# Smaller zero buffer, with table clears and the final table load split into throttled pieces and the SP queue reordered

A Trainium2 kernel in raw Bass, reviewed for correctness before it was run.

## The reference

~~~python
import numpy as np
import jax
import jax.numpy as jnp
def _softmax(x, axis=-1):
    return jax.nn.softmax(x, axis=axis)
def _gelu(x):
    return jax.nn.gelu(x, approximate=True)
def _silu(x):
    return jax.nn.silu(x)
def _sigmoid(x):
    return jax.nn.sigmoid(x)
def _layernorm(x, axis=-1, eps=1e-05):
    m = jnp.mean(x, axis=axis, keepdims=True)
    v = jnp.var(x, axis=axis, keepdims=True)
    return (x - m) / jnp.sqrt(v + eps)
def _scatter_add(tgt, idx, src, axis=0):
    return tgt.at[idx].add(src)
def _segment_sum(src, seg, n):
    return jax.ops.segment_sum(src, seg, n)
kernel_name = 'mk_gnn_preln_d1_gnn_r8_34202f'
def setup_inputs(seed: int=0):
    np.random.seed(seed)
    _w = jnp.asarray
    def _rec_inputs():
        import jax
        import jax.numpy as jnp
        _gk = jax.random.key(seed)
        x = -0.000202 + 1 * jax.random.normal(jax.random.fold_in(_gk, 1), (6250, 128), jnp.float32)
        _s = jax.random.randint(jax.random.fold_in(_gk, 2), (100000,), 0, 6250, jnp.int32)
        _d = jax.random.randint(jax.random.fold_in(_gk, 3), (100000,), 0, 6250, jnp.int32)
        _loop = jnp.arange(6250, dtype=jnp.int32)
        src = jnp.concatenate([_s, _d, _loop])
        dst = jnp.concatenate([_d, _s, _loop])
        _o = jnp.argsort(dst, stable=True)
        src = src[_o]
        dst = dst[_o]
        edge_attr_32 = 0.000103221 + 1.00003 * jax.random.normal(jax.random.fold_in(_gk, 12), (206250, 32), jnp.float32)
        edge_weight = jax.random.uniform(jax.random.fold_in(_gk, 13), (206250,), jnp.float32, 0.0, 1)
        return (x, src, dst, edge_attr_32, edge_weight)
    x, src, dst, edge_attr_32, edge_weight = _rec_inputs()
    def _L0_gnn_setup():
        import jax, jax.numpy as jnp
        import numpy as np
        N_NODES = 6250
        N_EDGES = 200000
        IN_CH = 128
        EDGE_DIM = 32
        OUT_CH = 128
        key = jax.random.key(seed)
        ks = jax.random.split(key, 6)
        x = jax.random.normal(ks[0], (N_NODES, IN_CH), dtype=jnp.float32)
        row = jax.random.randint(ks[1], (N_EDGES,), 0, N_NODES, dtype=jnp.int32)
        col = jax.random.randint(ks[2], (N_EDGES,), 0, N_NODES, dtype=jnp.int32)
        norm = jax.random.uniform(ks[3], (N_EDGES,), dtype=jnp.float32)
        edge_attr = jax.random.normal(ks[4], (N_EDGES, EDGE_DIM), dtype=jnp.float32)
        fan = IN_CH + EDGE_DIM + OUT_CH
        std = jnp.sqrt(6.0 / fan)
        W = jax.random.uniform(ks[5], (IN_CH + EDGE_DIM, OUT_CH), dtype=jnp.float32, minval=-std, maxval=std)
        b = jnp.zeros((OUT_CH,), dtype=jnp.float32)
        return {'x': x, 'row': row, 'col': col, 'norm': norm, 'edge_attr': edge_attr, 'W': W, 'b': b}
    _L0_gnn_all = _L0_gnn_setup()
    _L0_gnn_in = {k: v for k, v in _L0_gnn_all.items() if k in ('W', 'b')}
    del _L0_gnn_all
    return {'x': x, 'src': src, 'dst': dst, 'edge_attr_32': edge_attr_32, 'edge_weight': edge_weight, 'L0_gnn_W': _L0_gnn_in['W'], 'L0_gnn_b': _L0_gnn_in['b']}
def reference(x, src, dst, edge_attr_32, edge_weight, L0_gnn_W, L0_gnn_b):
    import jax
    import jax.numpy as jnp
    def _L0_gnn_ref(x, row, col, norm, edge_attr, W, b):
        import jax, jax.numpy as jnp
        import numpy as np
        N_NODES = 6250
        N_EDGES = 200000
        IN_CH = 128
        EDGE_DIM = 32
        OUT_CH = 128
        msg_x = norm[:, None] * x[col]
        agg = jax.ops.segment_sum(msg_x, row, num_segments=N_NODES)
        msg_e = norm[:, None] * edge_attr
        agg_e = jax.ops.segment_sum(msg_e, row, num_segments=N_NODES)
        out = jnp.concatenate([agg, agg_e], axis=1)
        return out @ W + b
    h = jnp.maximum(_layernorm(x, axis=-1), 0.0)
    x = x + _L0_gnn_ref(h, src, dst, edge_weight, edge_attr_32, L0_gnn_W, L0_gnn_b)
    return x
_drawn_inputs = setup_inputs
def setup_inputs(seed=0):
    import zlib
    import numpy as np
    out = dict(_drawn_inputs(seed))
    spreads = {'L0_gnn_b': (0.0, 0.541)}
    factors = {}
    for name, (base, spread) in spreads.items():
        noise = np.random.default_rng([zlib.crc32(name.encode()), seed]).standard_normal(out[name].shape)
        drawn = base * np.exp(spread * noise) if base else spread * noise
        out[name] = jnp.asarray(drawn.astype(out[name].dtype))
    for name, factor in factors.items():
        out[name] = (out[name] * factor).astype(out[name].dtype)
    return out
~~~

## The kernel before

This version passed the check below.

~~~python
from contextlib import ExitStack
import concourse.bass as bass
from concourse import mybir
ALU = mybir.AluOpType
ACT = mybir.ActivationFunctionType
AX = mybir.AxisListType
F32 = mybir.dt.float32
BF16 = mybir.dt.bfloat16
I32 = mybir.dt.int32
P = 128
TRIPLE = 3
CHUNKS = 12
TRIPLES = CHUNKS // TRIPLE
GROUP = CHUNKS * P
SLOTS = 3
TURN = SLOTS * TRIPLES
TABLES = 4
ROWS_RING = 6
LAG = 2
START = 8
NEVER = 8192
def gnn_kernel(nc, x, src, dst, edge_attr, edge_weight, W, b, out):
    N, F = x.shape
    E, D = edge_attr.shape
    WIN = P - D - 1
    ONE = WIN
    NG = -(-E // (GROUP * SLOTS)) * SLOTS
    TURNS = NG // SLOTS
    FULL = (NG - 1) * GROUP
    SHORT = -(-(E - FULL) // P)
    SPAN = SHORT * P
    PAD = FULL + SPAN - E
    NT = -(-N // P)
    NF = N // P
    NR = N - NF * P
    QUAD = 4
    QUADS = -(-NT // QUAD)
    WINDOWS = -(-N // WIN)
    G_ROWS = (NT + 1) * P
    G_ALL = -(-(N + WINDOWS * WIN) // P) * P
    C1 = F + 1
    assert F == P and D == 32 and 0 < SHORT <= CHUNKS and SPAN <= E and TURNS > 2
    assert CHUNKS * SLOTS % TABLES == 0 and TURN % ROWS_RING == 0
    tables = [nc.dram_tensor(f"table{r}", (N, F), F32).ap() for r in range(TABLES)]
    g_dram = nc.dram_tensor("g_rows", (G_ALL, F), F32).ap()
    w_last = nc.dram_tensor("weights_of_last_group", (SPAN,), F32).ap()
    hl_dram = nc.dram_tensor("src_high_low", (2, FULL + SPAN), BF16).ap()
    ends_dram = nc.dram_tensor("group_ends", (2, 2 * NG), I32).ap()
    ctx = ExitStack()
    with ctx:
        def sb(name, shape, dt):
            return ctx.enter_context(nc.sbuf_tensor(name, shape, dt))
        def bank(name):
            return ctx.enter_context(nc.psum_tensor(name, [P, 512], F32))
        def sem(name):
            return ctx.enter_context(nc.semaphore(name))
        cuts = [0, 4, 16, 32, NF]
        STEP = 6
        parts = [(t, min(t + STEP, NF), P) for t in range(0, NF, STEP)] + [(NF, NF + 1, NR)]
        ident = sb("ident", [P, P], F32)
        ones2 = sb("ones2", [2, P], BF16)
        slot_no = sb("slot_no", [P, WIN], I32)
        slot_nof = sb("slot_nof", [P, WIN], F32)
        power_i = sb("power_i", [P, 1], I32)
        power = power_i[:].bitcast(F32)
        limit = sb("limit", [P, 1], F32)
        part_no = sb("part_no", [P, 1], I32)
        one_row = sb("one_row", [P, 1], F32)
        ramp_i = sb("ramp_i", [1, WINDOWS], I32)
        live = sb("live", [P, 1], F32)
        x_sb = sb("x_sb", [P, NT, F], F32)
        xb_sb = sb("xb_sb", [P, NT, F], F32)
        b_sb = sb("b_sb", [P, F], F32)
        wx_sb = sb("wx_sb", [F, F], F32)
        stats = sb("stats", [P, NT, 6], F32)
        mv = sb("mv", [P, NT, 2], F32)
        minus_mean = sb("minus_mean", [P, NT], F32)
        var_eps = sb("var_eps", [P, NT], F32)
        sigma = sb("sigma", [P, NT], F32)
        rstd = sb("rstd", [P, NT], F32)
        h_sb = sb("h_sb", [P, NT, F], F32)
        hT_sb = sb("hT_sb", [P, 2, QUAD, P], F32)
        g_sb = sb("g_sb", [P, NT + 1, F], F32)
        zeros = sb("zeros", [P, N // 2], F32)
        SRC_ROW = (FULL + SPAN) // P
        src_all = sb("src_all", [P, SRC_ROW], I32)
        high_i = sb("high_i", [P, SRC_ROW], I32)
        high = sb("high", [P, SRC_ROW], BF16)
        low = sb("low", [P, SRC_ROW], BF16)
        HALF = GROUP // 2
        DP = 2 * NG // 3
        dst_all = sb("dst_all", [DP, 3, HALF], I32)
        ends = sb("ends", [DP, 2, 3], I32)
        ends_row = sb("ends_row", [1, 2, NG, 2], I32)
        ends_bc = sb("ends_bc", [P, NG, 2], I32)
        row_min = sb("row_min", [1, NG], I32)
        row_max = sb("row_max", [1, NG], I32)
        row_span = sb("row_span", [1, NG], I32)
        widest = sb("widest", [1, 1], F32)
        wider = sb("wider", [1, WINDOWS], F32)
        wider_n = sb("wider_n", [1, 1], F32)
        more_i = sb("more_i", [1, 1], I32)
        win_base = sb("win_base", [P, NG], F32)
        ea_sb = sb("ea_sb", [P, SLOTS, CHUNKS, D], F32)
        src_sb = sb("src_sb", [P, SLOTS, CHUNKS], I32)
        dst_sb = sb("dst_sb", [P, SLOTS, CHUNKS], I32)
        w_sb = sb("w_sb", [P, SLOTS, CHUNKS], F32)
        hl_sb = sb("hl_sb", [2, SLOTS, GROUP], BF16)
        G_sb = sb("G_sb", [P, SLOTS, C1], F32)
        q_sb = sb("q_sb", [P, SLOTS, CHUNKS], F32)
        X_sb = sb("X_sb", [P, SLOTS, CHUNKS, P], F32)
        S_sb = sb("S_sb", [P, 2, TRIPLE, P], F32)
        M_sb = sb("M_sb", [P, 2, TRIPLE, P], F32)
        rows_sb = sb("rows_sb", [P, ROWS_RING, TRIPLE, C1], F32)
        later = sb("later", [P, ROWS_RING, TRIPLE], F32)
        index = sb("index", [P, ROWS_RING, TRIPLE], I32)
        bc_ps = [bank(f"bc_ps{i}") for i in range(2)]
        M_ps = [bank(f"M_ps{i}") for i in range(2)]
        Y_ps = [bank(f"Y_ps{i}") for i in range(2)]
        g_ps = M_ps + Y_ps
        G_BANKS = len(g_ps)
        x_in = [sem(f"x_in{i}") for i in range(4)]
        wx_in = sem("wx_in")
        we_in = sem("we_in")
        b_in = sem("b_in")
        dst_in = sem("dst_in")
        src_in = sem("src_in")
        zeros_set = sem("zeros_set")
        const_set = sem("const_set")
        g_slots_set = sem("g_slots_set")
        x_tail_set = sem("x_tail_set")
        ends_set = sem("ends_set")
        ends_out = sem("ends_out")
        ends_in = sem("ends_in")
        chain = sem("chain")
        passes_set = sem("passes_set")
        high_i_set = sem("high_i_set")
        high_set = sem("high_set")
        low_set = sem("low_set")
        hl_out = sem("hl_out")
        w_out = sem("w_out")
        x_bias_set = sem("x_bias_set")
        slots_set = sem("slots_set")
        table_set = [sem(f"table_set{r}") for r in range(TABLES)]
        mean_set = sem("mean_set")
        var_set = sem("var_set")
        h_set = sem("h_set")
        sigma_set = sem("sigma_set")
        hT_ready = sem("hT_ready")
        hT_set = sem("hT_set")
        g_ready = sem("g_ready")
        g_set = sem("g_set")
        g_out = sem("g_out")
        past_out = sem("past_out")
        edges_in = [sem(f"edges_in{s}") for s in range(SLOTS)]
        window_in = [sem(f"window_in{s}") for s in range(SLOTS)]
        slot_taken = sem("slot_taken")
        q_set = sem("q_set")
        same_row = sem("same_row")
        same_set = sem("same_set")
        M_ready = sem("M_ready")
        M_set = sem("M_set")
        Y_ready = sem("Y_ready")
        rows_set = sem("rows_set")
        later_set = sem("later_set")
        index_set = sem("index_set")
        sent = sem("sent")
        table_done = [sem(f"table_done{r}") for r in range(TABLES)]
        live_cleared = sem("live_cleared")
        windows_moved = sem("windows_moved")
        pass_begun = sem("pass_begun")
        tables_over = sem("tables_over")
        last_in = sem("last_in")
        sum_in = [sem(f"sum_in{i}") for i in range(len(parts))]
        sum_set = sem("sum_set")
        sum_chain = sem("sum_chain")
        sum_out = sem("sum_out")
        CONSTS = 6
        ALL_CONSTS = CONSTS + 2
        def part_of(t):
            return max(i for i in range(4) if cuts[i] <= t)
        def done(t):
            return t + 1 + START
        def adds(r, kind, c=SLOTS * CHUNKS):
            ring = TABLES if kind == "middle" else TABLES - 1
            if kind == "last":
                c = min(c, (SLOTS - 1) * CHUNKS + SHORT)
            return len(range(r, c, ring)) if r < ring else 0
        def added(r, p, i, kind, c):
            a_pass = (TURNS - 1) * adds(r, "middle") + adds(r, "last")
            if kind == "first":
                return adds(r, kind, c)
            return p * a_pass + i * adds(r, "middle") + (adds(r, "first") - adds(r, "middle") + adds(r, kind, c))
        def all_turns(eng, turn, after_first=None, before_more=None, next_pass=None):
            eng.wait_ge(passes_set, 1)
            more = eng.value_load(more_i[0:1, 0:1], min_val=0, max_val=WINDOWS - 1)
            turn(0, 0, 0, "first")
            if after_first:
                after_first()
            with eng.Fori(1, TURNS - 1) as i:
                turn(0, i, i, "middle")
            with eng.If(more > 0):
                if before_more:
                    before_more()
                with eng.Fori(0, more) as p:
                    turn(p, p * TURNS + (TURNS - 1), TURNS - 1, "last")
                    if next_pass:
                        next_pass(p + 1)
                    with eng.Fori(0, TURNS - 1) as i:
                        turn(p + 1, p * TURNS + i + TURNS, i, "middle")
            turn(more, more * TURNS + (TURNS - 1), TURNS - 1, "last")
            return more
        block = ctx.enter_context(nc.Block())
        def rows_of(a, t0, t1):
            return a[t0 * P:t1 * P, :].rearrange("(t p) f -> p t f", p=P)
        acc_in = [h_sb, xb_sb, g_sb, x_sb]
        LAST = TABLES - 1
        def load_part(sp, r, part, loaded):
            t0, t1, np_ = part
            to = acc_in[r][0:np_, t0:t1, :]
            if np_ == P:
                sp.dma_start(to, rows_of(tables[r], t0, t1)).then_inc(loaded, 16)
            else:
                sp.dma_start(to[:, 0, :], tables[r][NF * P:N, :]).then_inc(loaded, 16)
        def clear_table(eng, r, half):
            flat = tables[r].rearrange("n f -> (n f)").rearrange("(p h c) -> h p c", p=P, h=2)
            eng.dma_start(flat[half], zeros[:]).then_inc(table_set[r], 16)
        @block.sync
        def _(sp):
            for i in range(4):
                sp.dma_start(x_sb[:, cuts[i]:cuts[i + 1], :], rows_of(x, cuts[i], cuts[i + 1])).then_inc(x_in[i], 16)
                if i == 0:
                    sp.dma_start(wx_sb[:], W[0:F, :]).then_inc(wx_in, 16)
            sp.wait_ge(x_tail_set, 1)
            sp.dma_start(x_sb[0:NR, NF, :], x[NF * P:N, :]).then_inc(x_in[3], 16)
            sp.wait_ge(g_slots_set, 1)
            for s in range(SLOTS):
                sp.dma_start(G_sb[WIN + 1:P, s, 0:F], W[F:F + D, :]).then_inc(we_in, 16)
            sp.wait_ge(zeros_set, 1)
            clear_table(sp, 1, 0)
            sp.wait_ge(ends_set, 1)
            for a in range(2):
                sp.dma_start(ends_dram[a, :].rearrange("(p s) -> p s", s=3), ends[:, a, :]).then_inc(ends_out, 16)
            sp.wait_ge(ends_out, 32)
            sp.dma_start(ends_row[:].rearrange("o a g h -> o (a g h)"), ends_dram.rearrange("a g -> (a g)")[None, :]).then_inc(ends_in, 16)
            sp.dma_start(ends_bc[:].rearrange("p g h -> p (g h)"), ends_dram[0, :].partition_broadcast(P)).then_inc(ends_in, 16)
            clear_table(sp, 1, 1)
            def store_g(i):
                t0, t1 = cuts[i], cuts[i + 1] if i < 3 else NT + 1
                sp.wait_ge(g_set, min(-(-t1 // QUAD), QUADS))
                sp.dma_start(rows_of(g_dram, t0, t1), g_sb[:, t0:t1, :]).then_inc(g_out, 16)
            store_g(0)
            store_g(1)
            sp.wait_ge(high_set, 1)
            sp.wait_ge(low_set, 1)
            for r, part in enumerate((high, low)):
                sp.dma_start(hl_dram[r, :].rearrange("(p c) -> p c", p=P), part[:]).then_inc(hl_out, 16)
            clear_table(sp, 2, 0)
            sp.wait_ge(x_bias_set, 1)
            sp.dma_start(rows_of(tables[0], 0, NF), xb_sb[:, 0:NF, :]).then_inc(table_set[0], 16)
            sp.dma_start(tables[0][NF * P:N, :], xb_sb[0:NR, NF, :]).then_inc(table_set[0], 16)
            store_g(2)
            clear_table(sp, 2, 1)
            store_g(3)
            def load_edges(s, group, short):
                k = SHORT if short else CHUNKS
                e0 = E - SPAN if short else group * GROUP
                sp.dma_start(hl_sb[:, s, :].rearrange("r (p k) -> r p k", k=CHUNKS)[:, :, 0:k] if short else hl_sb[:, s, :],
                             hl_dram[:, FULL:FULL + SPAN].rearrange("r (p k) -> r p k", k=k) if short
                             else hl_dram[:, bass.ds(e0, GROUP)]).then_inc(edges_in[s], 16)
                for to, of in ((src_sb, src), (dst_sb, dst), (w_sb, edge_weight)):
                    some = w_last[:] if short and of is edge_weight else of[bass.ds(e0, k * P)]
                    sp.dma_start(to[:, s, 0:k], some.rearrange("(p k) -> p k", p=P)).then_inc(edges_in[s], 16)
                sp.dma_start(ea_sb[:, s, 0:k, :], edge_attr[bass.ds(e0, k * P), :].rearrange("(p k) d -> p k d", p=P)).then_inc(edges_in[s], 16)
            def load_window(s, group, p):
                base = sp.value_load(row_min[0:1, bass.ds(group, 1)], min_val=0, max_val=N - 1)
                sp.dma_start(G_sb[0:WIN, s, 0:F], g_dram[bass.ds(base + p * WIN, WIN), :]).then_inc(window_in[s], 16)
            def turn(p, n, i, kind):
                if kind == "first":
                    sp.wait_ge(hl_out, 32)
                    sp.wait_ge(w_out, 32)
                    for s in range(SLOTS):
                        load_edges(s, s, False)
                    sp.wait_ge(g_out, 64)
                    for s in range(SLOTS):
                        load_window(s, s, 0)
                    return
                for s in range(SLOTS):
                    group = i * SLOTS + s
                    sp.wait_ge(index_set, done(n * TURN - TURN + s * TRIPLES + TRIPLES - 1))
                    sp.sem_inc(slot_taken, 1)
                    load_edges(s, group, kind == "last" and s == SLOTS - 1)
                    load_window(s, group, p)
            def after_first():
                for half in range(2):
                    clear_table(sp, LAST, half)
            def clear_past_end():
                most = zeros.shape[1] // F
                cut = [*range(G_ROWS, G_ALL, most * P), G_ALL]
                for a0, a1 in zip(cut, cut[1:]):
                    sp.dma_start(g_dram[a0:a1, :].rearrange("(p c) f -> p (c f)", p=P), zeros[:, 0:(a1 - a0) // P * F]).then_inc(past_out, 16)
                sp.wait_ge(past_out, 16 * (len(cut) - 1))
            more = all_turns(sp, turn, after_first, clear_past_end)
            for r in (LAST, *range(LAST)):
                sp.wait_ge(table_done[r], added(r, more, TURNS - 1, "last", SLOTS * CHUNKS) * 16)
                sp.sem_inc(tables_over, 1)
                if r == LAST:
                    for part in ((0, NF, P), parts[-1]):
                        load_part(sp, r, part, last_in)
            for part, loaded in zip(parts, sum_in):
                for r in range(LAST):
                    load_part(sp, r, part, loaded)
        @block.scalar
        def _(act):
            flat = dst_all[:].rearrange("p s c -> p (s c)")
            row = 3 * HALF
            most = 80
            act.dma_start(b_sb[:], b.partition_broadcast(P)).then_inc(b_in, 16)
            act.dma_start(flat[0:most, :], dst[0:most * row].rearrange("(p c) -> p c", c=row)).then_inc(dst_in, 16)
            act.dma_start(flat[most:DP - 1, :], dst[most * row:(DP - 1) * row].rearrange("(p c) -> p c", c=row)).then_inc(dst_in, 16)
            act.dma_start(flat[DP - 1:DP, 0:HALF], dst[None, (DP - 1) * row:FULL]).then_inc(dst_in, 16)
            act.dma_start(flat[DP - 1:DP, HALF:row], dst[None, E - GROUP:E]).then_inc(dst_in, 16)
            row = SRC_ROW
            most = 112
            act.dma_start(src_all[0:most, :], src[0:most * row].rearrange("(p c) -> p c", c=row)).then_inc(src_in, 16)
            act.dma_start(src_all[most:P - 1, :], src[most * row:(P - 1) * row].rearrange("(p c) -> p c", c=row)).then_inc(src_in, 16)
            act.dma_start(src_all[P - 1:P, 0:row - SPAN], src[None, (P - 1) * row:FULL]).then_inc(src_in, 16)
            act.dma_start(src_all[P - 1:P, row - SPAN:row], src[None, E - SPAN:E]).then_inc(src_in, 16)
            act.dma_start(w_last[None, PAD:SPAN], edge_weight[None, FULL:E]).then_inc(w_out, 16)
            act.wait_ge(zeros_set, 1)
            act.dma_start(w_last[None, 0:PAD], zeros[0:1, 0:PAD]).then_inc(w_out, 16)
            def make_h(q):
                t0, t1 = q * QUAD, min(q * QUAD + QUAD, NT)
                act.wait_ge(mean_set, part_of(t0) + 1)
                for t in range(t0, t1):
                    last = act.activation(h_sb[:, t, :], x_sb[:, t, :], ACT.Relu, bias=minus_mean[:, t:t + 1])
                last.then_inc(h_set, 1)
            def copy_hT(q):
                n = min(QUAD, NT - q * QUAD)
                act.wait_ge(hT_ready, q + 1)
                if q >= 2:
                    act.wait_ge(g_ready, q - 1)
                act.copy(hT_sb[:, q % 2, 0:n, :], bc_ps[q % 2][:, 0:n * P].rearrange("p (t c) -> p t c", c=P)).then_inc(hT_set, 1)
            for q in range(QUADS):
                if q == G_BANKS:
                    act.wait_ge(var_set, 1)
                    act.sqrt(sigma[:], var_eps[:]).then_inc(sigma_set, 1)
                if q == QUADS // 2:
                    act.wait_ge(high_i_set, 1)
                    act.copy(high[:], high_i[:]).then_inc(high_set, 1)
                make_h(q)
                if q >= 1:
                    copy_hT(q - 1)
            copy_hT(QUADS - 1)
            act.sem_inc(M_set, START)
            act.sem_inc(rows_set, START)
            def copy_M(t, u):
                act.wait_ge(M_ready, done(t))
                act.wait_ge(Y_ready, done(t - 2))
                act.copy(M_sb[:, u % 2].rearrange("p k c -> p (k c)"), M_ps[u % 2][:, 0:TRIPLE * P]).then_inc(M_set, 1)
            def copy_rows(t, u):
                act.wait_ge(Y_ready, done(t))
                act.wait_ge(sent, done(t - ROWS_RING + 2))
                act.copy(rows_sb[:, u % ROWS_RING].rearrange("p k c -> p (k c)"), Y_ps[u % 2][:, 0:TRIPLE * C1]).then_inc(rows_set, 1)
            def turn(p, n, i, kind):
                for u in range(TURN):
                    t = n * TURN + u
                    copy_M(t, u)
                    if not (kind == "first" and u == 0):
                        copy_rows(t - 1, (u - 1) % TURN)
            more = all_turns(act, turn)
            copy_rows(more * (TURNS * TURN) + (TURNS * TURN - 1), TURN - 1)
            for i, (t0, t1, np_) in enumerate(parts):
                act.wait_ge(sum_set, i + 1)
                of = acc_in[LAST][0:np_, t0:t1, :]
                if np_ == P:
                    act.dma_start(rows_of(out, t0, t1), of).then_inc(sum_out, 16)
                else:
                    act.dma_start(out[NF * P:N, :], of[:, 0, :]).then_inc(sum_out, 16)
            act.wait_ge(sum_out, 16 * len(parts))
        @block.gpsimd
        def _(pool):
            pool.memset(x_sb[:, NF, :], 0.0).then_inc(x_tail_set, 1)
            pool.memset(ident[:], 0.0).then_inc(const_set, 1)
            pool.iota(slot_no[:], [[1, WIN]], base=0, channel_multiplier=0).then_inc(const_set, 1)
            pool.iota(power_i[:], [[1, 1]], base=(127 + 63) << 23, channel_multiplier=-(1 << 23)).then_inc(const_set, 1)
            pool.iota(part_no[:], [[1, 1]], base=0, channel_multiplier=1).then_inc(const_set, 1)
            pool.iota(ramp_i[:], [[WIN, WINDOWS]], base=WIN, channel_multiplier=0).then_inc(const_set, 1)
            pool.memset(live[:], 1.0).then_inc(const_set, 1)
            pool.memset(G_sb[:], 0.0).then_inc(g_slots_set, 1)
            pool.wait_ge(const_set, CONSTS)
            pool.affine_select(out=ident[:], in_=ident[:], compare_op=ALU.not_equal, fill=1.0, base=0, pattern=[[-1, P]], channel_multiplier=1).then_inc(const_set, 1)
            pool.memset(ones2[:], 1.0).then_inc(const_set, 1)
            pool.memset(zeros[:], 0.0).then_inc(zeros_set, 1)
            pool.memset(g_sb[:, NT, :], 0.0).then_inc(g_slots_set, 1)
            pool.wait_ge(b_in, 16)
            for i in range(4):
                pool.wait_ge(x_in[i], 16 + 16 * (i == 3))
                t0, t1 = cuts[i], cuts[i + 1] + (i == 3)
                last = pool.tensor_tensor(xb_sb[:, t0:t1, :], x_sb[:, t0:t1, :], b_sb[:].unsqueeze(1).to_broadcast([P, t1 - t0, F]), ALU.add)
            last.then_inc(x_bias_set, 1)
            pool.sem_inc(sent, START)
            bound = pool.alloc_register("last_row")
            def turn(p, n, i, kind):
                for u in range(TURN):
                    t = n * TURN + u
                    for k in range(TRIPLE):
                        c = u * TRIPLE + k
                        if kind == "last" and c >= (SLOTS - 1) * CHUNKS + SHORT:
                            break
                        r = c % (TABLES if kind == "middle" else LAST)
                        if kind == "first" and c < LAST:
                            pool.wait_ge(table_set[r], 32)
                        else:
                            pool.wait_ge(table_done[r], added(r, p, i, kind, c) * 16)
                        if k == 0:
                            pool.wait_ge(index_set, done(t))
                        over = k == TRIPLE - 1 or (kind == "last" and c == (SLOTS - 1) * CHUNKS + SHORT - 1)
                        pool.reg_alu(bound, pool.zero_reg, N - 1, ALU.add)
                        pool.indirect_dma_start(
                            tables[r], bass.IndirectOffsetOnAxis(index[:, u % ROWS_RING, k:k + 1], 0),
                            rows_sb[:, u % ROWS_RING, k, 0:F], None, bounds_check=bound, oob_is_err=False,
                            compute_op=ALU.add, engine_sem=sent if over else None).then_inc(table_done[r], 16)
            def after_first():
                pool.wait_ge(table_set[LAST], 32)
            def next_pass(p):
                missing = (CHUNKS - SHORT) // TRIPLE
                pool.wait_ge(sent, done(p * (TURNS * TURN) - 1 - missing))
                pool.sem_inc(sent, missing)
            all_turns(pool, turn, after_first, next_pass=next_pass)
        @block.vector
        def _(dve):
            steps_done = [0]
            def small(ins):
                steps_done[0] += 1
                ins.then_inc(chain, 1)
                dve.wait_ge(chain, steps_done[0])
            dve.wait_ge(const_set, CONSTS)
            dve.tensor_copy(slot_nof[:], slot_no[:])
            dve.tensor_scalar(limit[:], power, 2.5, None, ALU.mult)
            small(dve.tensor_scalar(one_row[:], part_no[:], float(ONE), None, ALU.is_equal))
            dve.wait_ge(g_slots_set, 1)
            dve.tensor_copy(X_sb[:, :, :, ONE].rearrange("p s k -> p (s k)"), power.to_broadcast([P, SLOTS * CHUNKS]))
            dve.tensor_copy(G_sb[:, :, F], one_row[:].to_broadcast([P, SLOTS])).then_inc(slots_set, 1)
            for i in range(4):
                dve.wait_ge(x_in[i], 16 + 16 * (i == 3))
                tiles = range(cuts[i], cuts[i + 1] + (i == 3))
                for t in tiles:
                    last = dve.bn_stats(stats[:, t, :], x_sb[:, t, :])
                small(last)
                for t in tiles:
                    last = dve.bn_aggr(mv[:, t, :], stats[:, t, :])
                small(last)
                dve.tensor_scalar(minus_mean[:, tiles[0]:tiles[-1] + 1], mv[:, tiles[0]:tiles[-1] + 1, 0], -1.0, None, ALU.mult).then_inc(mean_set, 1)
            dve.tensor_scalar(var_eps[:], mv[:, :, 1], 1e-5, None, ALU.add).then_inc(var_set, 1)
            def least_and_greatest():
                dve.wait_ge(dst_in, 64)
                dve.tensor_reduce(ends[:, 0, :], dst_all[:], AX.X, ALU.min)
                dve.tensor_reduce(ends[:, 1, :], dst_all[:], AX.X, ALU.max).then_inc(ends_set, 1)
            def high_and_low():
                dve.wait_ge(src_in, 64)
                dve.tensor_scalar(high_i[:], src_all[:], -P, None, ALU.bitwise_and).then_inc(high_i_set, 1)
                dve.wait_ge(high_i_set, 1)
                dve.tensor_tensor(low[:], src_all[:], high_i[:], ALU.subtract).then_inc(low_set, 1)
            def scale_g(q):
                n = min(QUAD, NT - q * QUAD)
                t0 = q * QUAD
                dve.wait_ge(g_ready, q + 1)
                dve.tensor_tensor(g_sb[:, t0:t0 + n, :], g_ps[q % G_BANKS][:, 0:n * P].rearrange("p (t c) -> p t c", c=P),
                                  rstd[:, t0:t0 + n].unsqueeze(2).to_broadcast([P, n, F]), ALU.mult).then_inc(g_set, 1)
            high_and_low()
            dve.wait_ge(sigma_set, 1)
            small(dve.reciprocal(rstd[:], sigma[:]))
            for q in range(QUADS):
                if q == G_BANKS:
                    least_and_greatest()
                scale_g(q)
            dve.wait_ge(ends_in, 32)
            dve.tensor_tensor(row_min[:], ends_row[:, 0, :, 0], ends_row[:, 0, :, 1], ALU.min)
            small(dve.tensor_tensor(row_max[:], ends_row[:, 1, :, 0], ends_row[:, 1, :, 1], ALU.max))
            dve.tensor_tensor(win_base[:], ends_bc[:, :, 0], ends_bc[:, :, 1], ALU.min)
            small(dve.tensor_tensor(row_span[:], row_max[:], row_min[:], ALU.subtract))
            small(dve.tensor_reduce(widest[:], row_span[:], AX.X, ALU.max))
            small(dve.tensor_scalar(wider[:], ramp_i[:], widest[:, 0:1], None, ALU.is_le))
            small(dve.tensor_reduce(wider_n[:], wider[:], AX.X, ALU.add))
            dve.tensor_copy(more_i[:], wider_n[:]).then_inc(passes_set, 1)
            dve.sem_inc(same_set, START)
            dve.sem_inc(index_set, START)
            dve.sem_inc(later_set, START)
            def prepare(p, i, n, s):
                group = i * SLOTS + s
                whole = n * SLOTS + s
                dve.wait_ge(edges_in[s], (n + 1) * (5 * 16))
                dve.tensor_scalar(q_sb[:, s, :], dst_sb[:, s, :], win_base[:, bass.ds(group, 1)], None, ALU.subtract).then_inc(q_set, 1)
                dve.scalar_tensor_tensor(X_sb[:, s, :, WIN + 1:P], ea_sb[:, s, :, :], live[:, 0:1],
                                         w_sb[:, s, :].unsqueeze(2).to_broadcast([P, CHUNKS, D]), ALU.mult, ALU.mult)
                dve.wait_ge(q_set, whole + 1)
            def make_X_S(t, u):
                s, v = u // TRIPLES, u % TRIPLES
                for k in range(TRIPLE * v, TRIPLE * v + TRIPLE):
                    dve.tensor_scalar(X_sb[:, s, k, 0:WIN], slot_nof[:], q_sb[:, s, k:k + 1], w_sb[:, s, k:k + 1], ALU.is_equal, ALU.mult)
                dve.wait_ge(same_row, done(t))
                dve.wait_ge(M_ready, done(t - 2))
                dve.tensor_tensor(S_sb[:, u % 2], bc_ps[u % 2][:, 0:TRIPLE * P].rearrange("p (k c) -> p k c", c=P),
                                  src_sb[:, s, TRIPLE * v:TRIPLE * v + TRIPLE].unsqueeze(2).to_broadcast([P, TRIPLE, P]),
                                  ALU.is_equal).then_inc(same_set, 1)
            def make_index(t, u):
                s, v = u // TRIPLES, u % TRIPLES
                o = u % ROWS_RING
                dve.wait_ge(rows_set, done(t))
                dve.tensor_scalar(later[:, o, :], rows_sb[:, o, :, F], limit[:, 0:1], float(NEVER), ALU.is_gt, ALU.mult).then_inc(later_set, 1)
                dve.wait_ge(later_set, done(t))
                dve.tensor_tensor(index[:, o, :], later[:, o, :], src_sb[:, s, TRIPLE * v:TRIPLE * v + TRIPLE], ALU.add).then_inc(index_set, 1)
            def turn(p, n, i, kind):
                for u in range(TURN):
                    t = n * TURN + u
                    if u % TRIPLES == 0:
                        prepare(p, i, n, u // TRIPLES)
                    make_X_S(t, u)
                    if not (kind == "first" and u < LAG):
                        make_index(t - LAG, (u - LAG) % TURN)
            def next_pass(p):
                dve.memset(live[:], 0.0).then_inc(live_cleared, 1)
                dve.wait_ge(live_cleared, p)
                dve.tensor_scalar(win_base[:], win_base[:], float(WIN), None, ALU.add).then_inc(windows_moved, 1)
                dve.wait_ge(windows_moved, p)
                dve.sem_inc(pass_begun, 1)
            more = all_turns(dve, turn, next_pass=next_pass)
            for u in range(TURN - LAG, TURN):
                make_index(more * (TURNS * TURN) + (TURNS * TURN - TURN + u), u)
            dve.wait_ge(last_in, 32)
            for i, (t0, t1, np_) in enumerate(parts):
                dve.wait_ge(sum_in[i], 16 * LAST)
                acc = [a[0:np_, t0:t1, :] for a in acc_in]
                for r in range(LAST - 1):
                    dve.tensor_tensor(acc[LAST], acc[LAST], acc[r], ALU.add).then_inc(sum_chain, 1)
                    dve.wait_ge(sum_chain, i * (LAST - 1) + r + 1)
                dve.tensor_tensor(acc[LAST], acc[LAST], acc[LAST - 1], ALU.add).then_inc(sum_set, 1)
        @block.tensor
        def _(pe):
            pe.wait_ge(const_set, ALL_CONSTS)
            pe.wait_ge(wx_in, 16)
            def project(q):
                n = min(QUAD, NT - q * QUAD)
                pe.wait_ge(hT_set, q + 1)
                if q >= G_BANKS:
                    pe.wait_ge(g_set, q - G_BANKS + 1)
                for t in range(n):
                    last = pe.matmul(g_ps[q % G_BANKS][:, t * P:(t + 1) * P], hT_sb[:, q % 2, t, :], wx_sb[:], start=True, stop=True)
                last.then_inc(g_ready, 1)
            for q in range(QUADS):
                n = min(QUAD, NT - q * QUAD)
                pe.wait_ge(h_set, q + 1)
                if q >= 2:
                    pe.wait_ge(hT_set, q - 1)
                for t in range(n):
                    last = pe.transpose(bc_ps[q % 2][:, t * P:(t + 1) * P], h_sb[:, q * QUAD + t, :], ident[:])
                last.then_inc(hT_ready, 1)
                if q >= 1:
                    project(q - 1)
            project(QUADS - 1)
            pe.sem_inc(same_row, START)
            pe.sem_inc(M_ready, START)
            pe.sem_inc(Y_ready, START)
            pe.wait_ge(g_set, QUADS)
            pe.wait_ge(slots_set, 1)
            pe.wait_ge(we_in, 16 * SLOTS)
            def spread(t, u, n):
                s, v = u // TRIPLES, u % TRIPLES
                if v == 0:
                    pe.wait_ge(edges_in[s], (n + 1) * (5 * 16))
                pe.wait_ge(same_set, done(t - 2))
                hl = hl_sb[:, s, :].rearrange("r (p k) -> r k p", k=CHUNKS)[:, TRIPLE * v:TRIPLE * v + TRIPLE, :]
                pe.matmul(bc_ps[u % 2][:, 0:TRIPLE * P].rearrange("p (k c) -> p k c", c=P), ones2[:], hl, start=True, stop=True).then_inc(same_row, 1)
            def sum_same(t, u):
                s, v = u // TRIPLES, u % TRIPLES
                pe.wait_ge(same_set, done(t))
                pe.wait_ge(M_set, done(t - 2))
                for k in range(TRIPLE):
                    last = pe.matmul(M_ps[u % 2][:, k * P:(k + 1) * P], X_sb[:, s, TRIPLE * v + k, :], S_sb[:, u % 2, k, :], start=True, stop=True)
                last.then_inc(M_ready, 1)
            def messages(t, u, n):
                s = u // TRIPLES
                if u % TRIPLES == 0:
                    pe.wait_ge(window_in[s], (n + 1) * 16)
                pe.wait_ge(M_set, done(t))
                pe.wait_ge(rows_set, done(t - 2))
                for k in range(TRIPLE):
                    last = pe.matmul(Y_ps[u % 2][:, k * C1:(k + 1) * C1], M_sb[:, u % 2, k, :], G_sb[:, s, :], start=True, stop=True)
                last.then_inc(Y_ready, 1)
            def turn(p, n, i, kind):
                for u in range(TURN):
                    t = n * TURN + u
                    spread(t, u, n)
                    if not (kind == "first" and u < 1):
                        sum_same(t - 1, (u - 1) % TURN)
                    if not (kind == "first" and u < 2):
                        messages(t - 2, (u - 2) % TURN, n - (u < 2))
            more = all_turns(pe, turn)
            n = more * TURNS + (TURNS - 1)
            t = n * TURN + (TURN - 1)
            sum_same(t, TURN - 1)
            messages(t - 1, TURN - 2, n)
            messages(t, TURN - 1, n)
_INS = ["x", "src", "dst", "edge_attr_32", "edge_weight", "L0_gnn_W", "L0_gnn_b"]
_OUTS = [((6250, 128), "float32")]
def kernel(**inputs):
    import numpy as _np
    import concourse.bacc as _bacc
    from concourse import mybir as _mybir
    from concourse.bass_utils import run_bass_kernel_spmd as _run
    nc = _bacc.Bacc("TRN2", target_bir_lowering=False, num_devices=1)
    arrays, args = {}, []
    for name in _INS:
        a = _np.ascontiguousarray(inputs[name])
        arrays[f"in_{name}_dram"] = a
        args.append(nc.dram_tensor(f"in_{name}_dram", a.shape, _mybir.dt.from_np(a.dtype), kind="ExternalInput").ap())
    for i, (shape, dtype) in enumerate(_OUTS):
        dt = _mybir.dt.from_np(_np.dtype(dtype))
        args.append(nc.dram_tensor(f"out_{i}_dram", shape, dt, kind="ExternalOutput").ap())
    gnn_kernel(nc, *args)
    r = _run(nc, [arrays], core_ids=[0])
    return r.results[0]["out_0_dram"]
~~~

## The change

The zero buffer shrinks from half a table row block to a tenth, and each table clear reads it several times through a broadcast source. The clear of the fourth table and the final load of that table are cut into smaller DMAs with about two in flight, so that these bulk transfers do not crowd out other traffic. The first table's seed and the early clears are issued sooner on the SP queue. The last store of projected rows moves behind the first edge loads.

~~~diff
--- before.py
+++ after.py
@@ -14,8 +14,9 @@
 GROUP = CHUNKS * P
 SLOTS = 3
 TURN = SLOTS * TRIPLES
 TABLES = 4
+PIECES = 10
 ROWS_RING = 6
 LAG = 2
 START = 8
 NEVER = 8192
@@ -80,9 +81,9 @@
         rstd = sb("rstd", [P, NT], F32)
         h_sb = sb("h_sb", [P, NT, F], F32)
         hT_sb = sb("hT_sb", [P, 2, QUAD, P], F32)
         g_sb = sb("g_sb", [P, NT + 1, F], F32)
-        zeros = sb("zeros", [P, N // 2], F32)
+        zeros = sb("zeros", [P, N // PIECES], F32)
         SRC_ROW = (FULL + SPAN) // P
         src_all = sb("src_all", [P, SRC_ROW], I32)
         high_i = sb("high_i", [P, SRC_ROW], I32)
         high = sb("high", [P, SRC_ROW], BF16)
@@ -214,18 +215,19 @@
         def rows_of(a, t0, t1):
             return a[t0 * P:t1 * P, :].rearrange("(t p) f -> p t f", p=P)
         acc_in = [h_sb, xb_sb, g_sb, x_sb]
         LAST = TABLES - 1
+        HALF_CLEAR = PIECES // 2
         def load_part(sp, r, part, loaded):
             t0, t1, np_ = part
             to = acc_in[r][0:np_, t0:t1, :]
             if np_ == P:
                 sp.dma_start(to, rows_of(tables[r], t0, t1)).then_inc(loaded, 16)
             else:
                 sp.dma_start(to[:, 0, :], tables[r][NF * P:N, :]).then_inc(loaded, 16)
-        def clear_table(eng, r, half):
-            flat = tables[r].rearrange("n f -> (n f)").rearrange("(p h c) -> h p c", p=P, h=2)
-            eng.dma_start(flat[half], zeros[:]).then_inc(table_set[r], 16)
+        def clear_table(eng, r, a, b):
+            flat = tables[r].rearrange("n f -> (n f)").rearrange("(p h c) -> p h c", p=P, h=PIECES)
+            eng.dma_start(flat[:, a:b, :], zeros[:].unsqueeze(1).to_broadcast([P, b - a, N // PIECES])).then_inc(table_set[r], 16 * (b - a))
         @block.sync
         def _(sp):
             for i in range(4):
                 sp.dma_start(x_sb[:, cuts[i]:cuts[i + 1], :], rows_of(x, cuts[i], cuts[i + 1])).then_inc(x_in[i], 16)
@@ -236,16 +238,19 @@
             sp.wait_ge(g_slots_set, 1)
             for s in range(SLOTS):
                 sp.dma_start(G_sb[WIN + 1:P, s, 0:F], W[F:F + D, :]).then_inc(we_in, 16)
             sp.wait_ge(zeros_set, 1)
-            clear_table(sp, 1, 0)
+            clear_table(sp, 1, 0, HALF_CLEAR)
+            clear_table(sp, 1, HALF_CLEAR, PIECES)
+            sp.wait_ge(x_bias_set, 1)
+            sp.dma_start(rows_of(tables[0], 0, NF), xb_sb[:, 0:NF, :]).then_inc(table_set[0], 16)
+            sp.dma_start(tables[0][NF * P:N, :], xb_sb[0:NR, NF, :]).then_inc(table_set[0], 16)
             sp.wait_ge(ends_set, 1)
             for a in range(2):
                 sp.dma_start(ends_dram[a, :].rearrange("(p s) -> p s", s=3), ends[:, a, :]).then_inc(ends_out, 16)
             sp.wait_ge(ends_out, 32)
             sp.dma_start(ends_row[:].rearrange("o a g h -> o (a g h)"), ends_dram.rearrange("a g -> (a g)")[None, :]).then_inc(ends_in, 16)
             sp.dma_start(ends_bc[:].rearrange("p g h -> p (g h)"), ends_dram[0, :].partition_broadcast(P)).then_inc(ends_in, 16)
-            clear_table(sp, 1, 1)
             def store_g(i):
                 t0, t1 = cuts[i], cuts[i + 1] if i < 3 else NT + 1
                 sp.wait_ge(g_set, min(-(-t1 // QUAD), QUADS))
                 sp.dma_start(rows_of(g_dram, t0, t1), g_sb[:, t0:t1, :]).then_inc(g_out, 16)
@@ -254,15 +259,11 @@
             sp.wait_ge(high_set, 1)
             sp.wait_ge(low_set, 1)
             for r, part in enumerate((high, low)):
                 sp.dma_start(hl_dram[r, :].rearrange("(p c) -> p c", p=P), part[:]).then_inc(hl_out, 16)
-            clear_table(sp, 2, 0)
-            sp.wait_ge(x_bias_set, 1)
-            sp.dma_start(rows_of(tables[0], 0, NF), xb_sb[:, 0:NF, :]).then_inc(table_set[0], 16)
-            sp.dma_start(tables[0][NF * P:N, :], xb_sb[0:NR, NF, :]).then_inc(table_set[0], 16)
+            clear_table(sp, 2, 0, HALF_CLEAR)
             store_g(2)
-            clear_table(sp, 2, 1)
-            store_g(3)
+            clear_table(sp, 2, HALF_CLEAR, PIECES)
             def load_edges(s, group, short):
                 k = SHORT if short else CHUNKS
                 e0 = E - SPAN if short else group * GROUP
                 sp.dma_start(hl_sb[:, s, :].rearrange("r (p k) -> r p k", k=CHUNKS)[:, :, 0:k] if short else hl_sb[:, s, :],
@@ -280,8 +281,9 @@
                     sp.wait_ge(hl_out, 32)
                     sp.wait_ge(w_out, 32)
                     for s in range(SLOTS):
                         load_edges(s, s, False)
+                    store_g(3)
                     sp.wait_ge(g_out, 64)
                     for s in range(SLOTS):
                         load_window(s, s, 0)
                     return
@@ -291,10 +293,12 @@
                     sp.sem_inc(slot_taken, 1)
                     load_edges(s, group, kind == "last" and s == SLOTS - 1)
                     load_window(s, group, p)
             def after_first():
-                for half in range(2):
-                    clear_table(sp, LAST, half)
+                for a in range(0, PIECES, 2):
+                    if a >= 4:
+                        sp.wait_ge(table_set[LAST], 16 * (a - 2))
+                    clear_table(sp, LAST, a, a + 2)
             def clear_past_end():
                 most = zeros.shape[1] // F
                 cut = [*range(G_ROWS, G_ALL, most * P), G_ALL]
                 for a0, a1 in zip(cut, cut[1:]):
@@ -304,9 +308,11 @@
             for r in (LAST, *range(LAST)):
                 sp.wait_ge(table_done[r], added(r, more, TURNS - 1, "last", SLOTS * CHUNKS) * 16)
                 sp.sem_inc(tables_over, 1)
                 if r == LAST:
-                    for part in ((0, NF, P), parts[-1]):
+                    for i, part in enumerate(parts):
+                        if i >= 2:
+                            sp.wait_ge(last_in, 16 * (i - 1))
                         load_part(sp, r, part, last_in)
             for part, loaded in zip(parts, sum_in):
                 for r in range(LAST):
                     load_part(sp, r, part, loaded)
@@ -409,9 +415,9 @@
                         if kind == "last" and c >= (SLOTS - 1) * CHUNKS + SHORT:
                             break
                         r = c % (TABLES if kind == "middle" else LAST)
                         if kind == "first" and c < LAST:
-                            pool.wait_ge(table_set[r], 32)
+                            pool.wait_ge(table_set[r], 16 * PIECES if r else 32)
                         else:
                             pool.wait_ge(table_done[r], added(r, p, i, kind, c) * 16)
                         if k == 0:
                             pool.wait_ge(index_set, done(t))
@@ -421,9 +427,9 @@
                             tables[r], bass.IndirectOffsetOnAxis(index[:, u % ROWS_RING, k:k + 1], 0),
                             rows_sb[:, u % ROWS_RING, k, 0:F], None, bounds_check=bound, oob_is_err=False,
                             compute_op=ALU.add, engine_sem=sent if over else None).then_inc(table_done[r], 16)
             def after_first():
-                pool.wait_ge(table_set[LAST], 32)
+                pool.wait_ge(table_set[LAST], 16 * PIECES)
             def next_pass(p):
                 missing = (CHUNKS - SHORT) // TRIPLE
                 pool.wait_ge(sent, done(p * (TURNS * TURN) - 1 - missing))
                 pool.sem_inc(sent, missing)
@@ -527,9 +533,9 @@
                 dve.sem_inc(pass_begun, 1)
             more = all_turns(dve, turn, next_pass=next_pass)
             for u in range(TURN - LAG, TURN):
                 make_index(more * (TURNS * TURN) + (TURNS * TURN - TURN + u), u)
-            dve.wait_ge(last_in, 32)
+            dve.wait_ge(last_in, 16 * len(parts))
             for i, (t0, t1, np_) in enumerate(parts):
                 dve.wait_ge(sum_in[i], 16 * LAST)
                 acc = [a[0:np_, t0:t1, :] for a in acc_in]
                 for r in range(LAST - 1):
~~~

## The check

The check is the build for the chip, then a run in the instruction-level simulator with its race detector on. The run must end, and the outputs must be finite and agree with the reference within bounds. The ways it can end:

A. it passes
B. a data race: two accesses to the same memory (SBUF, PSUM or DRAM) that nothing orders, a PSUM bank conflict among them
C. a semaphore race: a wait that different increments can meet, or an increment or clear that is not ordered with a wait and can change what the wait sees
D. deadlock or hang: instructions wait on each other for ever, whether the build finds the cycle, the simulator stops, or the run times out
E. NaN or inf turns up in an output or on the way
F. wrong values: finite, but they differ from the reference by more than the check allows
G. a read of memory that was never written or still holds another tile's data, or an access out of bounds
H. the build refuses the kernel: no space, an operand or instruction that the hardware rules do not allow, or a check of the builder such as low-precision accumulation
I. the chip stops the program with an error

## The review, before the run

Numbers: N=6250, E=206250, NG=135, TURNS=45, NT=49, NF=48, SHORT=4, PAD=86. `parts` has 8+1=9 entries. `zeros` is now [128, 625].

**Clear shapes.** A table has 800000 elements, and 800000 = 128·10·625. So `"(p h c) -> p h c"` with h=10 gives c=625, and `flat[:, a:b, :]` matches the broadcast source [128, b-a, 625]. The source has step 0 in its middle dim, and a DMA source may repeat. The destination names each element once. Pieces 0..5 and 5..10, or the five pairs, cover everything and are disjoint.

**Other uses of `zeros`.** `zeros[0:1, 0:PAD]` needs 86 columns. In `clear_past_end`, `most` is 625//128=4, so the step is 512 rows. 12544−6400=6144 is exactly 12 steps, each reading 512 columns. The wait is 16·12 for 12 DMAs. Safe.

**Final counts.** Tables 1 and 2 get 80+80=160, and Pool waits `16 * PIECES if r else 32`. Table 0 still gets 32. The fourth table gets 5·32=160, and Pool's `after_first` waits 160. `last_in` gets 9·16=144, and DVE waits `16 * len(parts)`=144. Every consumer of data waits for the full total, so no data race follows from the split.

**Increment size.** DMA increments are now 32 and 80. These are multiples of 16, and the Trainium skill's DMA page says the sequencer adds the excess over 16. A builder check on this is possible but unlikely.

**Reordered SP queue.** `x_bias_set` comes from Pool and needs only `b_in` and `x_in`, all issued earlier, so waiting on it before `ends_set` closes no cycle. It still precedes `store_g(3)`, so the memset of `g_sb[:, NT, :]` stays ordered. `store_g(3)` waits g_set ≥ 13, which does not depend on the edge loads. The `g_out` wait of 64 still follows all four stores. No deadlock found.

**Buffers reused at the end.** `load_part` into `x_sb` still follows the `table_done` wait for LAST. The final sums still wait on per-part `sum_in`. Arithmetic is unchanged.

**Throttle waits.** These deserve the least trust. In `after_first`, `sp.wait_ge(table_set[LAST], 16 * (a - 2))` at a=4 waits for 32. By then two DMAs of +32 each have been issued on that semaphore and nothing orders their completions. The first DMA can meet the wait, the second can, or a mix of per-engine increments from both. At a=6 (64) and a=8 (96) the same holds, with one more DMA outstanding than the wait accounts for.

`sp.wait_ge(last_in, 16 * (i - 1))` repeats the pattern. At i=2 it waits for 16 with 32 in flight, and so on to 112 with 128 issued.

The skill's DMA page says completion is not FIFO per issuing engine. It also says that two in-flight DMAs sharing a semaphore can fill each other's count. Sharing the SP queue therefore does not decide which increment meets the wait.

No data hangs on these intermediate values, so results would be right. A detector that checks semaphores themselves would still object, because different increments can meet the wait.

The old code never does this. DMA waits are for the whole issued total (`g_out` 64, `hl_out` 32, `past_out`), or each slot or part has its own semaphore (`x_in[i]`, `sum_in[i]`, `edges_in[s]`). `table_done[r]` is waited in full before the next add. So the passing version gives no evidence that partial waits are accepted. The remaining way to pass is a detector that treats DMAs of one queue as ordered.

The `after_first` wait runs unconditionally on SP, so it would be met first.

A 33%, B 5%, C 50%, D 3%, E 1%, F 2%, G 1%, H 4%, I 1%.

Forecast: C

## The result

The version failed with a semaphore race.

~~~text
SemaphoreRace: SP (I-162) waits for semaphore $128 table_set3 >= 32, which can be met by SP (I-159) (incremented it to 32) and also by SP (I-160) (incremented it to 64): on hardware the wait may pass after either.
~~~

## The repair

A later version passed the same check. Against the failing version:

~~~diff
--- before.py
+++ after.py
@@ -171,7 +171,7 @@
         windows_moved = sem("windows_moved")
         pass_begun = sem("pass_begun")
         tables_over = sem("tables_over")
-        last_in = sem("last_in")
+        last_in = [sem(f"last_in{i}") for i in range(2)]
         sum_in = [sem(f"sum_in{i}") for i in range(len(parts))]
         sum_set = sem("sum_set")
         sum_chain = sem("sum_chain")
@@ -226,7 +226,7 @@
                 sp.dma_start(to[:, 0, :], tables[r][NF * P:N, :]).then_inc(loaded, 16)
         def clear_table(eng, r, a, b):
             flat = tables[r].rearrange("n f -> (n f)").rearrange("(p h c) -> p h c", p=P, h=PIECES)
-            eng.dma_start(flat[:, a:b, :], zeros[:].unsqueeze(1).to_broadcast([P, b - a, N // PIECES])).then_inc(table_set[r], 16 * (b - a))
+            eng.dma_start(flat[:, a:b, :], zeros[:].unsqueeze(1).to_broadcast([P, b - a, N // PIECES])).then_inc(table_set[r], 16)
         @block.sync
         def _(sp):
             for i in range(4):
@@ -294,9 +294,9 @@
                     load_edges(s, group, kind == "last" and s == SLOTS - 1)
                     load_window(s, group, p)
             def after_first():
-                for a in range(0, PIECES, 2):
-                    if a >= 4:
-                        sp.wait_ge(table_set[LAST], 16 * (a - 2))
+                for i, a in enumerate(range(0, PIECES, 2)):
+                    if i:
+                        sp.wait_ge(table_set[LAST], 16 * i)
                     clear_table(sp, LAST, a, a + 2)
             def clear_past_end():
                 most = zeros.shape[1] // F
@@ -311,8 +311,8 @@
                 if r == LAST:
                     for i, part in enumerate(parts):
                         if i >= 2:
-                            sp.wait_ge(last_in, 16 * (i - 1))
-                        load_part(sp, r, part, last_in)
+                            sp.wait_ge(last_in[i % 2], 16 * (i // 2))
+                        load_part(sp, r, part, last_in[i % 2])
             for part, loaded in zip(parts, sum_in):
                 for r in range(LAST):
                     load_part(sp, r, part, loaded)
@@ -416,7 +416,7 @@
                             break
                         r = c % (TABLES if kind == "middle" else LAST)
                         if kind == "first" and c < LAST:
-                            pool.wait_ge(table_set[r], 16 * PIECES if r else 32)
+                            pool.wait_ge(table_set[r], 32)
                         else:
                             pool.wait_ge(table_done[r], added(r, p, i, kind, c) * 16)
                         if k == 0:
@@ -428,7 +428,7 @@
                             rows_sb[:, u % ROWS_RING, k, 0:F], None, bounds_check=bound, oob_is_err=False,
                             compute_op=ALU.add, engine_sem=sent if over else None).then_inc(table_done[r], 16)
             def after_first():
-                pool.wait_ge(table_set[LAST], 16 * PIECES)
+                pool.wait_ge(table_set[LAST], 16 * (PIECES // 2))
             def next_pass(p):
                 missing = (CHUNKS - SHORT) // TRIPLE
                 pool.wait_ge(sent, done(p * (TURNS * TURN) - 1 - missing))
@@ -534,7 +534,8 @@
             more = all_turns(dve, turn, next_pass=next_pass)
             for u in range(TURN - LAG, TURN):
                 make_index(more * (TURNS * TURN) + (TURNS * TURN - TURN + u), u)
-            dve.wait_ge(last_in, 16 * len(parts))
+            for i in range(2):
+                dve.wait_ge(last_in[i], 16 * ((len(parts) + 1 - i) // 2))
             for i, (t0, t1, np_) in enumerate(parts):
                 dve.wait_ge(sum_in[i], 16 * LAST)
                 acc = [a[0:np_, t0:t1, :] for a in acc_in]
~~~

## Which parts matter

Each of these was run through the same check:

- only the part of the repair at lines 229 to 229 (from `eng.dma_start(flat[:, a:b, :], zeros[:].unsqueeze(1).to_broadcast([P, `) of the failing version: deadlocked ("DeadlockException: Deadlock detected! / simulate(): machine quiescent with 11 timeline(s) still parked — deadlock: /   core 0 I-1421: parked on SemWait { wait: SyncWait { sync_type: semaphore, id: 126, ant_name: Some("table_set1"), wait_mode: sem_ge_imm, wait_value: Some(160), wait_reg: None }, receive_overhead_ns: 8 }")
- only the part of the repair at lines 297 to 299 (from `for a in range(0, PIECES, 2):`) of the failing version: failed with a semaphore race ("SemaphoreRace: SP (I-161) waits for semaphore $128 table_set3 >= 16, which can be met part-way through SP (I-159) (incremented it to 32): on hardware the wait may pass before all of it has landed.")
- only the part of the repair at lines 419 to 419 (from `pool.wait_ge(table_set[r], 16 * PIECES if r else 32)`) of the failing version: failed with a semaphore race ("SemaphoreRace: Pool (I-1421) waits for semaphore $126 table_set1 >= 32, which can be met by SP (I-64) (incremented it to 80) and also by SP (I-65) (incremented it to 160): on hardware the wait may pass after either.")
- the repair without its part at lines 229 to 229 (from `eng.dma_start(flat[:, a:b, :], zeros[:].unsqueeze(1).to_broadcast([P, `) of the failing version: failed with a semaphore race ("SemaphoreRace: Pool (I-1422) waits for semaphore $126 table_set1 >= 32, which can be met by SP (I-64) (incremented it to 80) and also by SP (I-65) (incremented it to 160): on hardware the wait may pass after either.")
- the repair without its part at lines 297 to 299 (from `for a in range(0, PIECES, 2):`) of the failing version: deadlocked ("DeadlockException: Deadlock detected! / simulate(): machine quiescent with 5 timeline(s) still parked — deadlock: /   core 0 I-1518: parked on SemWait { wait: SyncWait { sync_type: semaphore, id: 154, ant_name: Some("index_set"), wait_mode: sem_ge_imm, wait_value: Some(19), wait_reg: None }, receive_overhead_ns: 8 }")
- the repair without its part at lines 419 to 419 (from `pool.wait_ge(table_set[r], 16 * PIECES if r else 32)`) of the failing version: deadlocked ("DeadlockException: Deadlock detected! / simulate(): machine quiescent with 11 timeline(s) still parked — deadlock: /   core 0 I-1422: parked on SemWait { wait: SyncWait { sync_type: semaphore, id: 126, ant_name: Some("table_set1"), wait_mode: sem_ge_imm, wait_value: Some(160), wait_reg: None }, receive_overhead_ns: 8 }")

## Why

The fault is the throttle wait in `after_first` on SP. `sp.wait_ge(table_set[LAST], 16 * (a - 2))` asks for part of what has already been issued on that semaphore.

The loop `for a in range(0, PIECES, 2)` calls `clear_table(sp, LAST, a, a + 2)`, and each call increments by `16 * (b - a)` = 32. At a=0 and a=2 there is no wait, so two DMAs are issued, worth 32 and 64 in total. At a=4 the wait is for 16·2 = 32.

That is the message: the wait for `table_set3 >= 32` can be met by I-159 (to 32) and also by I-160 (to 64). Either DMA can supply the count, and issuing both from SP does not order their completions. The waits at a=6 (64 of 96 issued) and a=8 (96 of 128) have the same shape, but the message names only the first.

**What removes it.** In the repair each clear adds 16, and trip i waits for `16 * i` after exactly i clears have been issued. The wait then demands everything outstanding, so only one state can meet it. This cures the race. It also leaves one clear in flight where the failing version aimed at two.

**The runs of parts.** The parts that touch `table_set` fit together only as a set.

- The new loop alone still adds 32 per clear. Its wait for 16 can be met "part-way through SP (I-159)", a race again.
- The increment of 16 alone leaves table 1 with 2·16 = 32 while Pool waits for 160, so it deadlocks. The repair without its line 419 fails in the same way.
- Line 419 alone makes Pool wait for 32 with two increments of 80 issued, a new race. The repair without line 229 gives the same race.
- The repair without the loop change keeps waits of 32, 64 and 96 against increments of 16. At a=6 three clears give 48 and SP waits for 64 for ever, before its `Fori`. No edges of turn 1 are loaded, and DVE stops in `prepare` at `edges_in[0]` >= 160. `make_index(10)` comes after that `prepare`, so `index_set` never reaches `done(10)` = 19. In the code, 19 is Pool's wait at t=10 of the first turn.

Line 229 makes `16 * i` the full total, so the cure needs it together with the new loop, and the Pool thresholds have to match the new increment. The new Pool wait of `16 * (PIECES // 2)` = 80 matches five clears of 16; it was not run alone.

**`last_in`.** The failing version has the same pattern there: at i=2 it waits for 16 with parts 0 and 1 issued (32). The repair alternates two semaphores. Part i waits for `16 * (i // 2)` on its own, which is exactly what has been issued on that one. Two loads stay in flight, and DVE's totals become 80 and 64. No run isolates this part, so whether the checker would have stopped there is not shown.

A smaller repair of the clears would keep the increment of 32 and both Pool totals, and wait for `16 * a` at every a > 0 (not run). No run shows whether full-total waits over increments of 32 pass.

The smaller `zeros` buffer, the broadcast source, and the moved seed of table 0 and `store_g(3)` are untouched by the repair.

## On a chip

The ambiguity is real on a chip: the Trainium skill's DMA page says completions are not FIFO per issuing engine and that DMAs sharing a semaphore can fill each other's count. These waits only throttle, though, and by the code the data consumers wait for full totals (160 and 144). The harm would be a looser limit on DMAs in flight, not wrong values; no chip run is shown.

## The review in hindsight

The review was right in both letter and line. The deciding step was counting what was outstanding at the wait: "By then two DMAs of +32 each have been issued on that semaphore and nothing orders their completions." It also noted that Pool's and DVE's waits are full totals, which separated a semaphore race from a data race.

It left one way to pass open, "a detector that treats DMAs of one queue as ordered". The result closes that: I-159 and I-160 are both SP instructions. Its forecast that the `after_first` wait would be met before the `last_in` one fits the message.

## What to carry to other kernels

When one DMA is split into several that share a semaphore, compare every wait with the total issued on that semaphore at that point; where nothing orders their completions, a smaller threshold can be met by more than one DMA, even from one queue. To keep n transfers in flight, rotate n semaphores so that each wait asks for the full count of its own. When the increment per DMA changes, change every threshold on that semaphore with it: the partial repairs above raced or deadlocked.
